# A change to a kernel

A Trainium2 kernel in raw Bass. Each change is traced through the code before it is run; then its result is given, and at the end why.

## The inputs

From the reference program:

~~~python
kernel_name = 'mk_prb_d2_jaxref_r8_2739e7'
~~~

The reference program's inputs, by name, type and shape:

~~~text
L0_attn_hidden_states: float32 [4, 512, 256]
L0_attn_w_qkv: float32 [768, 256]
L0_attn_b_qkv: float32 [768]
L0_attn_w_out: float32 [256, 256]
L0_attn_b_out: float32 [256]
L0_ffn_gate_weight: float32 [16, 256]
L0_ffn_w_gate: float32 [16, 256, 176]
L0_ffn_w_up: float32 [16, 256, 176]
L0_ffn_w_down: float32 [16, 176, 256]
L0_ffn_ws_gate: float32 [256, 352]
L0_ffn_ws_up: float32 [256, 352]
L0_ffn_ws_down: float32 [352, 256]
L1_attn_w_qkv: float32 [384, 256]
L1_attn_b_qkv: float32 [384]
L1_attn_w_out: float32 [256, 256]
L1_attn_b_out: float32 [256]
L1_ffn_W1: float32 [7, 256, 256]
L1_ffn_Wg: float32 [7, 256, 256]
L1_ffn_W2: float32 [7, 256, 256]
L1_ffn_Ws1: float32 [256, 256]
L1_ffn_Wsg: float32 [256, 256]
L1_ffn_Ws2: float32 [256, 256]
L1_ffn_gate_w: float32 [256, 7]
L1_ffn_gate_b: float32 [7]
L1_ffn_biases: float32 [7]
~~~

## The kernel

This version passes the check below. Parts that the changes do not touch are left out, as marked.

~~~python
import concourse.bass as bass
from concourse import mybir
from contextlib import ExitStack
P = 128
B, S, H = 4, 512, 256
T = B * S
TT = T // P
KH = H // P
QT = S // P
E0, TOP0, F0, FS0 = 16, 4, 176, 352
E1, TOP1, F1 = 7, 3, 256
NF0, G0 = 5, 5
NF1, G1 = 4, 4
WC = 2 * KH * P
WT = WC + H
WS = WT + P
NG, R, HD = 8, 4, 8
EPS = 1e-5
LN_COLS = 2 * (E0 + 1)
LN_COLS1 = 2 * (E1 + 1)
AW0 = KH * 3 * H + KH * H + KH * E0
AW1 = KH * (H + 2 * NG * HD) + KH * H + KH * (E1 + 1)
NSELQ = 2 * 4 * P
NSELK = 2 * NG * P
GATE_STEPS = 12
CF = P + 1 + E0 * E0 + E1 * E1 + R
BF = 6 + 3 + 2 * E1 + 2 * H
def program(nc, x_in, aw0_in, aw1_in, sel_in, ffn0_in, ffn1_in, const_in, bias_in, out):
# ... lines 29 to 31 left out
    with ctx:
# ... lines 33 to 40 left out
        wt = sb("wt", [P, T], f32r)
        raw = sb("raw", [P, NF0 * WS])
        awr = sb("awr", [P, max(2 * AW0, 2 * AW1 + NSELQ + NSELK)], f32r)
# ... lines 44 to 55 left out
        psum = ctx.enter_context(nc.psum_tensor("psum", [P, 8, 512], f32))
# ... lines 57 to 64 left out
        def carve(tensor):
            at = [0]
# ... lines 67 to 110 left out
        rec = tf(QT * R)
# ... lines 112 to 117 left out
        for nf in (NF0, NF1):
# ... lines 119 to 123 left out
        compared = [[work_f[:, a + i * n:a + (i + 1) * n] for i in range(2)]
# ... lines 125 to 127 left out
        s_raw, s_split, s_wh = sem("s_raw"), sem("s_split"), sem("s_wh")
        s_dve, s_xb, s_ve, s_rt = sem("s_dve"), sem("s_xb"), sem("s_ve"), sem("s_rt")
        s_xn, s_xnT, s_xh, s_xl = sem("s_xn"), sem("s_xnT"), sem("s_xh"), sem("s_xl")
        s_lg, s_ex, s_exd = sem("s_lg"), sem("s_ex"), sem("s_exd")
        s_gw, s_gt, s_wt = sem("s_gw"), sem("s_gt"), sem("s_wt")
        s_lc, s_g0, s_g1 = sem("s_lc"), sem("s_g0"), sem("s_g1")
        a_pj, a_hi, a_lo, a_vt, a_vx = sem("a_pj"), sem("a_hi"), sem("a_lo"), sem("a_vt"), sem("a_vx")
# ... lines 135 to 140 left out
        b_pj, b_kv, b_hi, b_lo, b_vt, b_va = (sem(n) for n in ("b_pj", "b_kv", "b_hi", "b_lo", "b_vt", "b_va"))
        b_sq, b_qs, b_sk, b_ks, b_sn, b_mx = (sem(n) for n in ("b_sq", "b_qs", "b_sk", "b_ks", "b_sn", "b_mx"))
        b_m1, b_m2, b_mt, b_qm, b_st, b_ex = (sem(n) for n in ("b_m1", "b_m2", "b_mt", "b_qm", "b_st", "b_ex"))
        b_km = sem("b_km")
        b_pv, b_ot, b_ox, b_rc, b_on, b_nt = (sem(n) for n in ("b_pv", "b_ot", "b_ox", "b_rc", "b_on", "b_nt"))
        b_nh, b_nl, b_o, b_y = (sem(n) for n in ("b_nh", "b_nl", "b_o", "b_y"))
        block = ctx.enter_context(nc.Block())
        SPLIT_A0 = 1
        SPLIT_F0 = SPLIT_A0
        SPLIT_A1 = SPLIT_F0 + G0 * NF0 + 1
# ... lines 151 to 158 stand in the diff
                sp.dma_start(x[:, b * QT:(b + 1) * QT, :],
                             x_in[b * S:(b + 1) * S, :].rearrange("(t p) h -> p t h", p=P)).then_inc(s_x[b], 16)
            sp.dma_start(const[:], const_in).then_inc(s_c, 16)
            sp.dma_start(bias[:], bias_in).then_inc(s_c, 16)
            sp.dma_start(raw[:, 0:AW0], aw0_in).then_inc(s_raw, 16)
            with sp.Fori(0, G0) as g:
                sp.wait_ge(s_split, g * NF0 + SPLIT_F0)
                sp.dma_start(raw[:], ffn0_in[bass.ts(g, P), :]).then_inc(s_raw, 16)
            sp.wait_ge(s_split, SPLIT_F0 + G0 * NF0)
            sp.dma_start(raw[:, 0:AW1], aw1_in).then_inc(s_raw, 16)
            sp.dma_start(raw[:, AW1:AW1 + NSELQ + NSELK], sel_in).then_inc(s_raw, 16)
            with sp.Fori(0, G1) as g:
                sp.wait_ge(s_split, g * NF1 + SPLIT_F1)
                sp.dma_start(raw[:, 0:NF1 * WS], ffn1_in[bass.ts(g, P), :]).then_inc(s_raw, 16)
            for b in range(B):
                sp.wait_ge(f_y[1], (G1 - 1) * B + b + 2)
# ... lines 175 to 178 left out
        def _(pool):
# ... lines 180 to 190 left out
            def add_bias(layer):
                pool.wait_ge(s_xn, (layer + 1) * TT)
                nc.gpsimd.tensor_tensor(x[:], x[:], bo[layer].unsqueeze(1).broadcast_to([P, TT, H]),
                                        ALU.add).then_inc(s_xb, 1)
            def split_tile(layer, f, wh):
                fw_hi, fw_lo = fw[layer]
                high(fw_hi[:, f, :], raw[:, f * WS:(f + 1) * WS]).then_inc(s_wh, 1)
                pool.wait_ge(s_wh, wh)
                nc.gpsimd.tensor_tensor(fw_lo[:, f, :], raw[:, f * WS:f * WS + WT],
                                        fw_hi[:, f, 0:WT].bitcast(f32), ALU.subtract).then_inc(s_split, 1)
# ... lines 201 to 208 left out
            for g in range(1, G0):
                pool.wait_ge(s_raw, g * 16 + 2 * 16)
                for f in range(NF0):
                    pool.wait_ge(f_dn[0], g * (B * NF0) + (f + 1 - NF0))
                    split_tile(0, f, g * NF0 + (1 + f + 1))
            pool.wait_ge(s_raw, (G0 + 3) * 16)
            high(awr[:, 0:AW1], raw[:, 0:AW1]).then_inc(s_wh, 1)
            pool.wait_ge(s_wh, 1 + G0 * NF0 + 1)
            high(awr[:, 2 * AW1:2 * AW1 + NSELQ + NSELK], raw[:, AW1:AW1 + NSELQ + NSELK])
            nc.gpsimd.tensor_tensor(awr[:, AW1:2 * AW1], raw[:, 0:AW1], awr[:, 0:AW1].bitcast(f32),
                                    ALU.subtract).then_inc(s_split, 1)
            for b in range(B):
                root(1, b)
            def key_copies(b, g):
                pool.wait_ge(b_ks, b * NG + (g + 1))
# ... lines 224 to 234 left out
            pool.wait_ge(s_raw, (G0 + 4) * 16)
# ... lines 236 to 241 left out
            for g in range(1, G1):
                pool.wait_ge(s_raw, g * 16 + (G0 + 4) * 16)
                for f in range(NF1):
                    pool.wait_ge(f_dn[1], g * (B * NF1) + (f + 1 - NF1))
                    split_tile(1, f, g * NF1 + (2 + G0 * NF0 + f + 1))
        @block.tensor
        def _(pe):
# ... lines 249 to 252 left out
            def tokens_t(layer, b):
                pe.wait_ge(s_xn, layer * TT + (b + 1) * QT)
                for k in range(KH):
                    for t in range(QT):
                        ins = nc.tensor.transpose(psum[:, xt_bank(layer, b, k), t * P:(t + 1) * P],
                                                  xn[:, b * QT + t, k * P:(k + 1) * P], ident)
                    ins.then_inc(s_xnT, 1)
            def logits(layer, b, o):
                gate_hi, gate_lo = (w0_hi[2], w0_lo[2]) if layer == 0 else (w1_hi[2], w1_lo[2])
                tok = slice(b * S, (b + 1) * S)
                for k in range(KH):
                    ins = mm3(o, gate_hi[k], gate_lo[k], xt_hi[:, k, tok], xt_lo[:, k, tok], k == 0, k == KH - 1)
                ins.then_inc(s_lg, 1)
# ... lines 266 to 272 left out
            def to_tokens(bank, y_hi, y_lo, w_hi, w_lo, first, last):
                for t in range(QT):
                    tok = slice(t * P, (t + 1) * P)
                    ins = mm3(psum[:, bank + t // 2, (t % 2) * H:(t % 2 + 1) * H], y_hi[:, tok], y_lo[:, tok],
                              w_hi, w_lo, first and t % 2 == 0, last and t % 2 == 1)
                return ins
# ... lines 279 to 288 stand in the diff
                rows = LN_COLS1 if layer else LN_COLS
                def up(j, g, g_off):
                    k, f = j // nf, j % nf
                    pe.wait_ge(s_split, g * nf + (split0 + f + 1 + g_off * nf))
                    if not (isinstance(g, int) and j < 2):
                        pe.wait_ge(h, g * nt + (j - 1 + g_off * nt))
                    tok = slice(k * S, (k + 1) * S)
                    for c in range(2):
                        for i in range(KH):
# ... lines 298 to 303 stand in the diff
                    k, f = j // nf, j % nf
                    pe.wait_ge(lo, g * nt + (j + 1))
                    if f == 0:
                        pe.wait_ge(yf, g * B + (k + 1))
                    to_tokens(6, h_hi[:, j % 4, :], h_lo[:, j % 4, :], fw_hi[:, f, WC:WT], fw_lo[:, f, WC:WT],
                              f == 0, f == nf - 1).then_inc(dn, 1)
                up(0, 0, 0)
                up(1, 0, 0)
                with pe.Fori(0, groups - 1) as g:
# ... lines 313 to 318 left out
                for j in range(nt):
                    if j + 2 < nt:
                        up(j + 2, groups - 1, 0)
# ... lines 322 to 333 left out
            def values_by_key0(b1):
# ... lines 335 to 340 left out
            def attention0(b, last):
                pe.wait_ge(a_lo, b * 4 + 4)
                for t in range(QT):
                    if t == 2:
                        pe.wait_ge(a_y, b + 1)
                    for i in range(KH):
                        q = slice(t * P, (t + 1) * P)
                        ins = mm3(psum[:, t, :], qk_hi[:, i, q], qk_lo[:, i, q], qk_hi[:, 2 + i, :],
                                  qk_lo[:, 2 + i, :], i == 0, i == KH - 1)
                    ins.then_inc(a_sc, 1)
# ... lines 351 to 359 stand in the diff
                if not last:
                    project0(4, 6, b + 1, 2)
# ... lines 362 to 367 left out
                if not last:
# ... lines 369 to 375 left out
            pe.wait_ge(s_split, SPLIT_A0)
            pe.wait_ge(s_xl, 4)
            project0(0, 4, 0, 0)
            tokens_t(0, B - 1)
            for b in range(B):
                if b % 2 == 0:
                    pe.wait_ge(s_xl, 6 + b)
                logits(0, b, psum[:, 4 + b, :])
# ... lines 384 to 388 left out
            pe.wait_ge(a_lo, 4)
            with pe.Fori(0, B - 1) as b:
# ... lines 391 to 399 stand in the diff
                    ins = mm3(o, w1_hi[0][:, i, n * P:(n + 1) * P], w1_lo[0][:, i, n * P:(n + 1) * P],
                              xt_hi[:, i, bass.ts(b1, S)], xt_lo[:, i, bass.ts(b1, S)], i == 0, i == KH - 1)
                ins.then_inc(b_pj, 1)
            def values_by_key(o):
                for t in range(QT):
                    ins = nc.tensor.transpose(o[:, t * P:(t + 1) * P], kv[:, t * P:(t + 1) * P], ident)
                ins.then_inc(b_vt, 1)
            def stack_q(g):
                nc.tensor.matmul(psum[:, 0, :], selq[:, 0, g % 4, :], qc_hi[:, g % NG // 4, :], start=True, stop=False)
                nc.tensor.matmul(psum[:, 0, :], selq[:, 1, g % 4, :], qc_lo[:, g % NG // 4, :],
                                 start=False, stop=True).then_inc(b_sq, 1)
            def stack_k(g):
                nc.tensor.matmul(psum[:, 0, :], selk[0:64, 0, g % NG, :], kc_hi[0:64, :], start=True, stop=False)
                nc.tensor.matmul(psum[:, 0, :], selk[0:64, 1, g % NG, :], kc_lo[0:64, :],
                                 start=False, stop=True).then_inc(b_sk, 1)
            def scores(b, g, i):
                if not (isinstance(b, int) and b * NG + g == 0 and i < 2):
# ... lines 417 to 428 left out
            def values(b, g, t):
# ... lines 430 to 432 left out
                if t == 0 and g == 0:
                    pe.wait_ge(b_va, b + 1)
# ... lines 435 to 449 left out
            TRANSPOSED = (0, 1, 3, 4, 8, 9, 12, 14)
            VALUED = (6, 10)
# ... lines 452 to 457 stand in the diff
                            pe.wait_ge(b_km, b * NG + (s + 1))
                    if front:
# ... lines 460 to 462 left out
                    if back:
                        if i in TRANSPOSED:
# ... lines 465 to 504 stand in the diff
                    maxima_t(b, s)
                if back:
                    values(b, s - 1, QT - 1)
            def sequence(b, last):
# ... lines 509 to 514 stand in the diff
                outputs_t(b, NG - 1)
# ... lines 516 to 551 stand in the diff
                        ins = nc.tensor.transpose(psum[:, 2 * b + k, t * P:(t + 1) * P],
                                                  on[:, b * QT + t, k * P:(k + 1) * P], ident)
                    ins.then_inc(b_nt, 1)
            for b in range(B):
                tok = slice(b * S, (b + 1) * S)
                pe.wait_ge(b_nl, 2 * b + 2)
                for i in range(KH):
# ... lines 559 to 566 stand in the diff
                return nc.scalar.copy(o, i)
            def high_parts(layer, b):
                for k in range(KH):
                    act.wait_ge(s_xnT, layer * 2 * B + b * KH + k + 1)
                    copy(xt_hi[:, k, b * S:(b + 1) * S], psum[:, xt_bank(layer, b, k), :]).then_inc(s_xh, 1)
# ... lines 572 to 576 left out
            def logits(layer, b, o):
                act.wait_ge(s_lg, layer * B + b + 1)
                copy(lt[layer][:, b, :], o).then_inc(s_lt, 1)
            def gating_exp(ne, count, n):
                act.wait_ge(s_ex, count)
                nc.scalar.activation(pr[:, 0:n, 0:ne], pr[:, 0:n, 0:ne], ACT.Exp).then_inc(s_exd, 1)
# ... lines 583 to 589 stand in the diff
                def group(g, norms):
                    for j in range(nt):
                        act.wait_ge(gu, g * nt + (j + 1))
                        nc.scalar.activation(sg[:, j % 2, :], psum[:, j % 2, :], ACT.Silu).then_inc(s, 1)
                        act.wait_ge(h, g * nt + (j + 1))
                        copy(h_hi[:, j % 4, :], hh[:, j % 2, :]).then_inc(hi, 1)
                        if norms and nf < j < nt - nf and j % nf == 3:
                            normalised(1, j // nf - 1)
                with act.Fori(0, groups - 1) as g:
                    group(g, False)
                group(groups - 1, layer == 0)
            for b in range(B):
# ... lines 602 to 608 stand in the diff
                for n in range(4):
                    act.wait_ge(a_pj, b1 * 6 + (n + 1))
                    nc.scalar.activation(qk_hi[:, n, :], psum[:, o0 + n, :], ACT.Identity, bias=bq0[:, n:n + 1]).then_inc(a_hi, 1)
            def values_projected(b1, o0):
                for n in (4, 5):
                    act.wait_ge(a_pj, b1 * 6 + (n + 1))
                    nc.scalar.activation(vt[:, n - 4, :], psum[:, o0 + n - 4, :], ACT.Identity, bias=bq0[:, n:n + 1]).then_inc(a_vt, 1)
            def values_by_key0(b1):
                for c in range(2):
                    act.wait_ge(a_vx, b1 * 2 + (c + 1))
                    copy(v_hi[:, 2 * c:2 * c + 2, :], psum[:, 6 + c, :].rearrange("p (t h) -> p t h", h=H)).then_inc(a_vh, 1)
            def attention0(b, last):
# ... lines 621 to 624 left out
                if not last:
                    projections(b + 1, 4)
                for t in range(QT):
                    act.wait_ge(a_pt, b * QT + (t + 1))
                    copy(p_hi[:, :, t * P:(t + 1) * P], psum[:, 4 + t, :].rearrange("p (c q) -> p c q", q=P)).then_inc(a_ph, 1)
                gating_exp(E0, b + 1, QT)
                if not last:
                    values_projected(b + 1, 2)
                for c in range(KH):
                    act.wait_ge(a_cx, b * 2 + (c + 1))
                    copy(c_hi[:, c, :], psum[:, c, :]).then_inc(a_ch, 1)
                if not last:
# ... lines 637 to 639 left out
            high_parts(0, B - 1)
            for b in range(B):
                logits(0, b, psum[:, 4 + b, :])
            values_projected(0, 4)
            values_by_key0(0)
            with act.Fori(0, B - 1) as b:
                attention0(b, False)
# ... lines 647 to 654 stand in the diff
                    nc.scalar.activation(kv[:], o, ACT.Identity, bias=bq1[:, 2:3]).then_inc(b_kv, 1)
                    nc.scalar.activation(kc_hi[:], o, ACT.Identity, bias=bq1[:, 2:3]).then_inc(b_hi, 1)
            def stack_q(b, g):
                act.wait_ge(b_sq, b * NG + (g + 1))
                copy(qs[g % 2], psum[:, 0, :]).then_inc(b_qs, 1)
            def stack_k(b, g):
                act.wait_ge(b_sk, b * NG + (g + 1))
                if g >= 1:
                    act.wait_ge(b_km, b * NG + g)
                nc.scalar.activation(ks, psum[:, 0, :], ACT.Identity, bias=kone).then_inc(b_ks, 1)
            def stage(b, s, last):
                back, stacks = s >= 1, not (last and s >= NG - 1)
                following = not last and s >= 1
                if last and s == NG:
                    gating_exp(E1, B + 1, TT)
                for t in range(QT):
                    if back:
                        g = s - 1
                        for h in range(2):
                            act.wait_ge(b_st, b * (2 * NG * QT) + ((g * QT + t) * 2 + h + 1))
                            if g * QT + t >= 2:
                                act.wait_ge(b_pv, b * (NG * QT) + (g * QT + t - 1))
                            nc.scalar.activation(pt[t % 2][:, 2 * h:2 * h + 2, :], psum[:, 3 + 2 * h:5 + 2 * h, :],
                                                 ACT.Exp, scale=float(HD) ** -0.5).then_inc(b_ex, 1)
                    if following and s == NG - 1:
                        if t == 0:
                            compact(2, b + 1, psum[:, 0, :])
                        if t == 1:
                            stack_q(b, s + 1)
                        if t == 2:
                            stack_k(b, s + 1)
                    elif stacks:
                        if t == 0:
                            stack_q(b, s + 1)
                        if t == 1:
                            stack_k(b, s + 1)
                        if t == 2 and following and s in (NG - 3, NG - 2):
                            compact(s - (NG - 3), b + 1, psum[:, 0, :])
                if back:
                    act.wait_ge(b_pv, b * (NG * QT) + s * QT)
                    if s >= 2:
                        act.wait_ge(b_ox, b * NG + (s - 1))
                    copy(ot[:], psum[:, 7, :]).then_inc(b_ot, 1)
# ... lines 698 to 715 stand in the diff
            for s in range(1, NG + 1):
                stage(B - 1, s, True)
            gating_weights(1)
            for n in range(2 * B):
                act.wait_ge(b_nt, n + 1)
                b, k = n // KH, n % KH
                copy(on_hi[:, k, b * S:(b + 1) * S], psum[:, n, :]).then_inc(b_nh, 1)
            feed_forward(1, NF1, G1)
        @block.vector
        def _(dve):
# ... lines 726 to 750 left out
            def low_parts(layer, b):
                for k in range(KH):
                    dve.wait_ge(s_xh, layer * 2 * B + b * KH + k + 1)
                    tok = slice(b * S, (b + 1) * S)
                    v.tensor_tensor(xt_lo[:, k, tok], psum[:, xt_bank(layer, b, k), :], xt_hi[:, k, tok].bitcast(f32),
                                    ALU.subtract).then_inc(s_xl, 1)
            def take_logits(layer, ne):
# ... lines 758 to 762 left out
                logits = psum[:, 4:8, :].rearrange("p b (t e) -> p (b t) e", e=P)[:, :, 0:ne]
                if layer == 0:
                    v.tensor_copy(lg[:, :, 0:ne], logits).then_inc(s_lc, 1)
                else:
                    v.tensor_tensor(lg[:, :, 0:ne], logits, gate_b.unsqueeze(1).broadcast_to([P, TT, ne]),
                                    ALU.add).then_inc(s_lc, 1)
                dve.wait_ge(s_lc, layer + 1)
            def gating(layer, ne, top, count, tiles, n, chain, base):
                step = [0]
                assert layer == 1 or n == QT
# ... lines 773 to 776 left out
                ne1 = ne + 1
                l, p, rk = lg[:, tiles, 0:ne], pr[:, 0:n, 0:ne], rank[:, 0:n, 0:ne]
                if layer == 0:
                    l = rank[:, QT:2 * QT, 0:ne]
                sm5, sm6, sm7 = (rs[:, i, 0:n] for i in (5, 6, 7))
                col = lambda c: c.unsqueeze(2).broadcast_to([P, n, ne])
                def exponents():
                    if layer == 0:
# ... lines 785 to 791 stand in the diff
                    then(v.tensor_tensor(p, p, col(sm7), ALU.mult))
                    ca, cb = (c[:, 0:n * ne * ne].rearrange("p (t a b) -> p t a b", a=ne, b=ne) for c in compared[layer])
                    if layer == 1:
                        then(v.tensor_tensor(l, p, route_b.unsqueeze(1).broadcast_to([P, n, ne]), ALU.add))
                    low = (low0, low1)[layer].rearrange("p (a b) -> p a b", b=ne).unsqueeze(1).broadcast_to([P, n, ne, ne])
                    other = l.unsqueeze(2).broadcast_to([P, n, ne, ne])
                    own = l.unsqueeze(3).broadcast_to([P, n, ne, ne])
                    v.tensor_tensor(ca, other, own, ALU.is_gt)
# ... lines 800 to 805 stand in the diff
                    if layer == 1:
                        then(v.reduce_sum(sm6, p, AX.X))
                        then(v.reciprocal(sm7, sm6))
                        then(v.tensor_tensor(p, p, col(sm7), ALU.mult))
                    g = gw[:, 0:TT * 2 * ne1].rearrange("p (t c) -> p t c", c=2 * ne1)[:, tiles, :]
# ... lines 811 to 817 stand in the diff
            def feed_forward(layer, nf, groups):
                gu, s, sp_, h, hi, lo, dn, yf = (q[layer] for q in (f_gu, f_s, f_p, f_h, f_hi, f_lo, f_dn, f_y))
                nt = B * nf
                v.memset(rs[:, 7, 0:1], 0.0).then_inc(yf, 1)
                def add_outputs(g, k):
                    dve.wait_ge(dn, g * nt + (k + 1) * nf)
                    add_to_tokens(slice(k % B * QT, (k % B + 1) * QT), 6).then_inc(yf, 1)
                def group(g, first, norms):
                    for j in range(nt):
                        dve.wait_ge(s, g * nt + (j + 1))
                        v.tensor_tensor(su[:, j % 2, :], sg[:, j % 2, :], psum[:, 2 + j % 2, :], ALU.mult).then_inc(sp_, 1)
                        dve.wait_ge(sp_, g * nt + (j + 1))
                        v.tensor_tensor(hh[:, j % 2, :], su[:, j % 2, :], psum[:, 4 + j % 2, :], ALU.mult).then_inc(h, 1)
                        if j % nf == 1 and (j > nf or not first):
                            add_outputs(g, j // nf - 1)
                        dve.wait_ge(hi, g * nt + (j + 1))
                        v.tensor_tensor(h_lo[:, j % 4, :], hh[:, j % 2, :], h_hi[:, j % 4, :].bitcast(f32),
                                        ALU.subtract).then_inc(lo, 1)
                        if norms and j > nf and j % nf == 2:
                            moments(1, j // nf - 1)
                            root(1, j // nf - 1)
                group(0, True, False)
                with dve.Fori(1, groups - 1) as g:
                    group(g, False, False)
                group(groups - 1, False, layer == 0)
                if layer == 0:
                    low_parts(1, 0)
                add_outputs(groups - 1, B - 1)
# ... lines 846 to 851 stand in the diff
                    dve.wait_ge(a_hi, b1 * 4 + (n + 1))
                    v.scalar_tensor_tensor(out=qk_lo[:, n, :], in0=psum[:, o0 + n, :], scalar=bq0[:, n:n + 1],
                                           in1=qk_hi[:, n, :].bitcast(f32), op0=ALU.add, op1=ALU.subtract).then_inc(a_lo, 1)
            for b in range(B):
                dve.wait_ge(s_x[b], 16)
# ... lines 857 to 870 stand in the diff
            take_logits(0, E0)
            def values_by_key0(b1):
                for c in range(2):
                    dve.wait_ge(a_vh, b1 * 2 + (c + 1))
                    v.tensor_tensor(v_lo[:, 2 * c:2 * c + 2, :], psum[:, 6 + c, :].rearrange("p (t h) -> p t h", h=H),
                                    v_hi[:, 2 * c:2 * c + 2, :].bitcast(f32), ALU.subtract).then_inc(a_vl, 1)
            def attention0(b, last):
# ... lines 878 to 882 left out
                for t in range(QT):
                    dve.wait_ge(a_e, b * QT + (t + 1))
                    v.reciprocal(sm[:, 3, t:t + 1], sm[:, 2, t:t + 1]).then_inc(a_r, 1)
                    dve.wait_ge(a_r, b * QT + (t + 1))
# ... lines 887 to 906 stand in the diff
            values_by_key0(0)
            dve.wait_ge(s_xb, 1)
            with dve.Fori(0, B - 1) as b:
# ... lines 910 to 924 stand in the diff
                else:
                    v.tensor_tensor(kc_lo[:], kv[:], kc_hi[:].bitcast(f32), ALU.subtract).then_inc(b_lo, 1)
            def values_by_key(b1, o):
                dve.wait_ge(b_vt, b1 + 1)
                v.tensor_copy(va[:, :, :, 0:HD], o.rearrange("p (t c) -> p t c", c=P)[:, :, 64:128]
                              .rearrange("p t (g d) -> p t g d", d=HD)).then_inc(b_va, 1)
            def normalise(b, g):
                dve.wait_ge(b_ox, b * NG + (g + 1))
                o = psum[:, 0, :].rearrange("p (q c) -> p q c", c=32)
                v.reciprocal(rec[:].unsqueeze(2), o[:, :, HD:HD + 1]).then_inc(b_rc, 1)
                dve.wait_ge(b_rc, b * NG + (g + 1))
                v.tensor_tensor(on[:, bass.ts(b, QT), g * 32:(g + 1) * 32].rearrange("p t (r d) -> p t r d", d=HD),
                                o[:, :, 0:HD].rearrange("p (t r) d -> p t r d", r=R),
                                rec[:].rearrange("p (t r) -> p t r", r=R).unsqueeze(3).broadcast_to([P, QT, R, HD]),
                                ALU.mult).then_inc(b_on, 1)
# ... lines 940 to 958 stand in the diff
                    if s >= 1:
                        dve.wait_ge(b_mt, b * NG + s)
                    m = mx[:, s % 2, :].unsqueeze(2)
                    z = mz[:].rearrange("p t r c -> p (t r) c")
                    v.tensor_scalar(z[:, :, 24:25], m, -1.0, None, ALU.mult).then_inc(b_m1, 1)
                    dve.wait_ge(b_m1, b * NG + (s + 1))
                    v.scalar_tensor_tensor(out=z[:, :, 25:26], in0=m, scalar=-1.0, in1=z[:, :, 24:25].bitcast(f32),
# ... lines 966 to 979 stand in the diff
                normalise(b, NG - 1)
                values_by_key(b + 1, psum[:, 0, :])
            for s in range(1, NG + 1):
                stage(B - 1, s, True)
            normalise(B - 1, NG - 1)
            for n in range(2 * B):
                dve.wait_ge(b_nh, n + 1)
                b, k = n // KH, n % KH
                v.tensor_tensor(on_lo[:, k, b * S:(b + 1) * S], psum[:, n, :], on_hi[:, k, b * S:(b + 1) * S].bitcast(f32),
                                ALU.subtract).then_inc(b_nl, 1)
            dve.wait_ge(s_xb, 2)
            for b in range(B):
                dve.wait_ge(b_o, b + 1)
                add_to_tokens(slice(b * QT, (b + 1) * QT), 2 * b).then_inc(b_y, 1)
            feed_forward(1, NF1, G1)
# ... lines 995 to 1068 left out
~~~

## The check

Each version is built for the chip and then run in the instruction-level simulator with its race detector on. The run must end, and the outputs must be finite and agree with the reference within bounds. A version can fail by a data race, a semaphore race, a deadlock, NaN or inf, wrong values, a read of memory that it has not written, or a refusal by the build. The simulator fills memory that was never written with NaN and refuses most reads of bytes that still belong to an earlier tile.

## Change 1, to the kernel above

~~~diff
--- before.py
+++ after.py
@@ -151,8 +151,10 @@
         SPLIT_F1 = SPLIT_A1
         def xt_bank(layer, b, k):
             return 2 * k + b if layer == 1 and b < 2 else 2 * b + k
-        def outputs_at(s, following):
-            return 13 if following and s in (NG - 3, NG - 2, NG - 1) else 10
+        def turns(s, following):
+            if following and s == NG - 1:
+                return {"project": 2, "stack_q": 5, "stack_k": 9, "outputs": 12}
+            return {"stack_q": 2, "stack_k": 5, "outputs": 9, "project": 11}
         @block.sync
         def _(sp):
             for b in range(B):
@@ -279,10 +281,10 @@
             def gating_transposes(layer, cols):
                 pe.wait_ge(s_gw, B + layer)
                 for t in range(TT):
-                    ins = nc.tensor.transpose(psum[:, 4 + t // 4, (t % 4) * P:(t % 4 + 1) * P],
+                    ins = nc.tensor.transpose(psum[:, 4 - layer + t // 4, (t % 4) * P:(t % 4 + 1) * P],
                                               gw[:, t * cols:t * cols + P].bitcast(f32), ident)
                 ins.then_inc(s_gt, 1)
-            def feed_forward(layer, nf, groups, split0):
+            def feed_forward(layer, nf, groups, split0, free):
                 gu, h, lo, dn, yf = (s[layer] for s in (f_gu, f_h, f_lo, f_dn, f_y))
                 fw_hi, fw_lo = fw[layer]
                 nt = B * nf
@@ -298,6 +300,9 @@
                             col = (c * KH + i) * P
                             mm3(psum[:, 2 * c + j % 2, :], fw_hi[:, f, col:col + P], fw_lo[:, f, col:col + P],
                                 xt_hi[:, i, tok], xt_lo[:, i, tok], i == 0, i == KH - 1)
+                    if isinstance(g, int) and j == 0:
+                        pe.wait_ge(s_wt, layer + 1)
+                        free()
                     nc.tensor.matmul(psum[:, 4 + j % 2, :], fw_hi[0:rows, f, WT:WS], wt[0:rows, tok],
                                      start=True, stop=True).then_inc(gu, 1)
                 def down(j, g):
@@ -351,9 +356,10 @@
                 pe.wait_ge(a_vl, b * 2 + 2)
                 if not last:
                     project0(0, 4, b + 1, 4)
-                    pe.wait_ge(a_lo, b * 4 + 8)
                 for t in range(QT):
                     pe.wait_ge(a_p, b * QT + (t + 1))
+                    if not last:
+                        pe.wait_ge(a_lo, b * 4 + (5 + t))
                     for c in range(QT):
                         ins = nc.tensor.transpose(psum[:, 4 + t, c * P:(c + 1) * P], prob[:, t, c * P:(c + 1) * P], ident)
                     ins.then_inc(a_pt, 1)
@@ -391,9 +397,8 @@
                 attention0(b, False)
             attention0(B - 1, True)
             gating_transposes(0, LN_COLS)
-            pe.wait_ge(s_wt, 1)
             pe.wait_ge(a_y, B + 1)
-            feed_forward(0, NF0, G0, SPLIT_F0)
+            feed_forward(0, NF0, G0, SPLIT_F0, lambda: None)
             NP, NQ = NG * QT * R, NG * QT
             def project(n, b1, o):
                 for i in range(KH):
@@ -452,6 +457,7 @@
             def stage(b, s, last):
                 front, back, stacks = not (last and s == NG), s >= 1, not (last and s >= NG - 1)
                 following = not last and s >= 1
+                turn = turns(s, following)
                 for i in range(QT * R):
                     if i == 0:
                         if front:
@@ -465,40 +471,38 @@
                             scores_t(b, s - 1, TRANSPOSED.index(i))
                         if i in VALUED:
                             values(b, s - 1, VALUED.index(i))
-                    if i == 2:
-                        if s == 1:
-                            pe.wait_ge(b_on, b * NG + 1)
-                        if following and s == NG - 1:
-                            project(2, b + 1, psum[:, 0, :])
-                        elif stacks:
-                            if s == 0:
-                                pe.wait_ge(b_ks, 1)
-                            stack_q(s + 1)
-                    if i == 7:
-                        if following and s == NG - 1:
+                    projects = following and s >= NG - 3
+                    if i == 2 and s == 1:
+                        pe.wait_ge(b_on, b * NG + 1)
+                    if i == turn["project"] and projects:
+                        if s < NG - 1:
+                            pe.wait_ge(b_on, b * NG + s)
+                        project((s - (NG - 3)) % 3, b + 1, psum[:, 0, :])
+                    if i == turn["stack_q"] and stacks:
+                        if s == 0:
+                            pe.wait_ge(b_ks, 1)
+                        if projects and s == NG - 1:
                             pe.wait_ge(b_hi, b * 3 + 6)
-                            stack_q(s + 1)
-                        elif stacks:
-                            pe.wait_ge(b_qs, b * NG + (s + 2))
-                            stack_k(s + 1)
-                    if i == 11:
-                        if following and s == NG - 1:
-                            pe.wait_ge(b_qs, b * NG + (s + 2))
+                        stack_q(s + 1)
+                    if i == turn["stack_k"] and stacks:
+                        pe.wait_ge(b_qs, b * NG + (s + 2))
+                        if projects and s == NG - 1:
                             pe.wait_ge(b_lo, b * 3 + 6)
-                            stack_k(s + 1)
-                        elif following and s in (NG - 3, NG - 2):
-                            pe.wait_ge(b_ks, b * NG + (s + 2))
-                            project(s - (NG - 3), b + 1, psum[:, 0, :])
-                    if i == outputs_at(s, following) and s >= 2:
-                        if following and s in (NG - 3, NG - 2):
-                            pe.wait_ge(b_lo, b * 3 + (s - (NG - 3) + 4))
-                        elif stacks:
+                        stack_k(s + 1)
+                    if i == turn["outputs"] and s >= 2:
+                        if stacks:
                             pe.wait_ge(b_ks, b * NG + (s + 2))
                         outputs_t(b, s - 2)
+                    if s == 0 and i in (3, 6, 9, 12):
+                        n = (3, 6, 9, 12).index(i)
+                        pe.wait_ge(s_xl, 2 * B + (6 if n < 2 else 8))
+                        logits(1, n, psum[:, 4 + n, :])
                 if back:
                     values(b, s - 1, 2)
                 if front:
-                    if s >= 2:
+                    if following and s in (NG - 3, NG - 2):
+                        pe.wait_ge(b_lo, b * 3 + (s - (NG - 3) + 4))
+                    elif s >= 2:
                         pe.wait_ge(b_on, b * NG + s)
                     else:
                         pe.wait_ge(b_ks, b * NG + (s + 2))
@@ -509,6 +513,7 @@
                 for s in range(1, NG + 1):
                     stage(b, s, last)
                 if last:
+                    gating_transposes(1, LN_COLS1)
                     pe.wait_ge(b_on, b * NG + NG)
                 else:
                     pe.wait_ge(b_qm, b * NG + (NG + 1))
@@ -516,36 +521,32 @@
                 if not last:
                     pe.wait_ge(b_on, b * NG + (NG + 1))
                     values_by_key(psum[:, 0, :])
-            for b in range(1, B - 1):
-                tokens_t(1, b)
+            tokens_t(1, 1)
+            tokens_t(1, 2)
             pe.wait_ge(s_split, SPLIT_A1)
+            pe.wait_ge(s_xl, 2 * B + 2)
+            project(2, 0, psum[:, 0, :])
+            project(0, 0, psum[:, 2, :])
             pe.wait_ge(s_xl, 2 * B + 4)
-            for n in range(3):
-                project(n, 0, psum[:, 1 + n, :])
-            tokens_t(1, B - 1)
-            pe.wait_ge(s_xl, 2 * B + 6)
-            logits(1, 0, psum[:, 4, :])
+            project(1, 0, psum[:, 1, :])
+            pe.wait_ge(b_lo, 1)
+            stack_k(0)
+            pe.wait_ge(b_kv, 1)
+            values_by_key(psum[:, 3, :])
+            pe.wait_ge(b_ks, 1)
             pe.wait_ge(b_lo, 3)
             stack_q(0)
-            logits(1, 1, psum[:, 5, :])
+            tokens_t(1, B - 1)
             pe.wait_ge(b_qs, 1)
-            stack_k(0)
-            pe.wait_ge(b_kv, 1)
-            values_by_key(psum[:, 1, :])
-            pe.wait_ge(s_xl, 2 * B + 8)
-            logits(1, 2, psum[:, 6, :])
-            logits(1, 3, psum[:, 7, :])
+            stage(0, 0, False)
             logits_by_token(1)
-            pe.wait_ge(b_va, 1)
-            stage(0, 0, False)
             pe.wait_ge(s_lc, 2)
             with pe.Fori(0, B - 1) as b:
                 sequence(b, False)
             sequence(B - 1, True)
-            gating_transposes(1, LN_COLS1)
             pe.wait_ge(b_on, B * NG + 1)
             for b in range(B):
-                if b == 2:
+                if b == 1:
                     pe.wait_ge(s_wt, 2)
                 for k in range(KH):
                     for t in range(QT):
@@ -559,8 +560,8 @@
                     ins = to_tokens(2 * b, on_hi[:, i, tok], on_lo[:, i, tok], w1_hi[1][:, i, :], w1_lo[1][:, i, :],
                                     i == 0, i == KH - 1)
                 ins.then_inc(b_o, 1)
-            pe.wait_ge(b_y, B)
-            feed_forward(1, NF1, G1, SPLIT_F1)
+            pe.wait_ge(b_y, 2)
+            feed_forward(1, NF1, G1, SPLIT_F1, lambda: pe.wait_ge(b_y, B))
         @block.scalar
         def _(act):
             def copy(o, i):
@@ -583,7 +584,7 @@
             def gating_weights(layer):
                 act.wait_ge(s_gt, layer + 1)
                 rows = LN_COLS1 if layer else LN_COLS
-                copy(wt[0:rows, :].rearrange("p (a b) -> p a b", a=B), psum[0:rows, 4:8, :]).then_inc(s_wt, 1)
+                copy(wt[0:rows, :].rearrange("p (a b) -> p a b", a=B), psum[0:rows, 4 - layer:8 - layer, :]).then_inc(s_wt, 1)
             def feed_forward(layer, nf, groups):
                 gu, s, h, hi = (q[layer] for q in (f_gu, f_s, f_h, f_hi))
                 nt = B * nf
@@ -602,7 +603,7 @@
                 normalised(0, b)
                 if b >= 1:
                     high_parts(0, b - 1)
-                if b == 1:
+                if b == 2:
                     act.wait_ge(s_raw, 16)
                     copy(awr[:, 0:AW0], raw[:, 0:AW0]).then_inc(s_wh, 1)
             def projections(b1, o0):
@@ -647,8 +648,8 @@
             attention0(B - 1, True)
             gating_weights(0)
             feed_forward(0, NF0, G0)
-            def compact(n, b1, o):
-                act.wait_ge(b_pj, b1 * 3 + (n + 1))
+            def compact(n, b1, o, at=None):
+                act.wait_ge(b_pj, b1 * 3 + ((n if at is None else at) + 1))
                 if n < 2:
                     nc.scalar.activation(qc_hi[:, n, :], o, ACT.Identity, bias=bq1[:, n:n + 1]).then_inc(b_hi, 1)
                 else:
@@ -698,18 +699,19 @@
             high_parts(1, 0)
             normalised(1, B - 2)
             high_parts(1, 1)
+            compact(2, 0, psum[:, 0, :], 0)
+            compact(0, 0, psum[:, 2, :], 1)
+            high_parts(1, 2)
             normalised(1, B - 1)
-            high_parts(1, 2)
-            for n in range(3):
-                compact(n, 0, psum[:, 1 + n, :])
+            stack_k(0, 0)
+            compact(1, 0, psum[:, 1, :], 2)
+            stack_q(0, 0)
             high_parts(1, 3)
+            stack_q(0, 1)
             logits(1, 0, psum[:, 4, :])
-            stack_q(0, 0)
-            logits(1, 1, psum[:, 5, :])
-            stack_k(0, 0)
-            logits(1, 2, psum[:, 6, :])
-            logits(1, 3, psum[:, 7, :])
-            stage(0, 0, False)
+            stack_k(0, 1)
+            for b in range(1, B):
+                logits(1, b, psum[:, 4 + b, :])
             with act.Fori(0, B - 1) as b:
                 for s in range(1, NG + 1):
                     stage(b, s, False)
@@ -785,7 +787,7 @@
                         then(v.tensor_copy(l, lg[:, tiles, 0:ne]))
                     then(v.reduce_max(sm5, l, AX.X))
                     v.tensor_tensor(p, l, col(sm5), ALU.subtract).then_inc(s_ex, 1)
-                def weights():
+                def comparisons():
                     dve.wait_ge(s_exd, count)
                     then(v.reduce_sum(sm6, p, AX.X))
                     then(v.reciprocal(sm7, sm6))
@@ -800,6 +802,8 @@
                     then(v.tensor_tensor(cb, other, own, ALU.is_equal))
                     then(v.tensor_tensor(cb, cb, low, ALU.mult))
                     then(v.tensor_tensor(ca, ca, cb, ALU.add))
+                def weights():
+                    ca = compared[layer][0][:, 0:n * ne * ne].rearrange("p (t a b) -> p t a b", a=ne, b=ne)
                     then(v.tensor_reduce(rk, ca, AX.X, ALU.add))
                     then(v.tensor_scalar(rk, rk, float(top), None, ALU.is_lt))
                     then(v.tensor_tensor(p, p, rk, ALU.mult))
@@ -811,7 +815,7 @@
                     then(v.tensor_scalar(g[:, :, 0:ne], p, 1.0, None, ALU.mult))
                     v.tensor_tensor(g[:, :, ne1:ne1 + ne], p, g[:, :, 0:ne].bitcast(f32), ALU.subtract).then_inc(s_gw, 1)
                     return step[0]
-                return exponents, weights
+                return exponents, comparisons, weights
             def add_to_tokens(tiles, bank):
                 return v.tensor_tensor(x[:, tiles, :], x[:, tiles, :],
                                        psum[:, bank:bank + 2, :].rearrange("p c (t h) -> p (c t) h", h=H), ALU.add)
@@ -846,6 +850,7 @@
                 if layer == 0:
                     dve.wait_ge(yf, groups * B + 1)
                     moments(1, B - 1)
+                    low_parts(1, 1)
                     root(1, B - 1)
             def projections(b1, o0):
                 for n in range(4):
@@ -857,14 +862,13 @@
                 moments(0, b)
                 if b >= 1:
                     root(0, b - 1)
-                if b >= 2:
-                    low_parts(0, b - 2)
-                if b == 2:
-                    dve.wait_ge(s_wh, 1)
-                    v.tensor_tensor(awr[:, AW0:2 * AW0], raw[:, 0:AW0], awr[:, 0:AW0].bitcast(f32),
-                                    ALU.subtract).then_inc(s_split, 1)
+            low_parts(0, 0)
             root(0, B - 1)
-            low_parts(0, B - 2)
+            low_parts(0, 1)
+            dve.wait_ge(s_wh, 1)
+            v.tensor_tensor(awr[:, AW0:2 * AW0], raw[:, 0:AW0], awr[:, 0:AW0].bitcast(f32),
+                            ALU.subtract).then_inc(s_split, 1)
+            low_parts(0, 2)
             dve.wait_ge(s_c, 32)
             projections(0, 0)
             low_parts(0, B - 1)
@@ -887,20 +891,21 @@
                     v.tensor_scalar(prob[:, t, :], prob[:, t, :], sm[:, 3, t:t + 1], None, ALU.mult).then_inc(a_p, 1)
                 if not last:
                     projections(b + 1, 4)
-                exponents, weights = gating(0, E0, TOP0, b + 1, bass.ts(b, QT), QT, s_g0, b * GATE_STEPS)
+                exponents, comparisons, weights = gating(0, E0, TOP0, b + 1, bass.ts(b, QT), QT, s_g0, b * GATE_STEPS)
                 exponents()
                 for t in range(QT):
                     dve.wait_ge(a_ph, b * QT + (t + 1))
                     q = slice(t * P, (t + 1) * P)
                     v.tensor_tensor(p_lo[:, :, q], psum[:, 4 + t, :].rearrange("p (c q) -> p c q", q=P),
                                     p_hi[:, :, q].bitcast(f32), ALU.subtract).then_inc(a_pl, 1)
-                steps = weights()
-                assert steps == GATE_STEPS, steps
+                comparisons()
                 for c in range(KH):
                     dve.wait_ge(a_ch, b * 2 + (c + 1))
                     v.tensor_tensor(c_lo[:, c, :], psum[:, c, :], c_hi[:, c, :].bitcast(f32), ALU.subtract).then_inc(a_cl, 1)
                 if not last:
                     values_by_key0(b + 1)
+                steps = weights()
+                assert steps == GATE_STEPS, steps
                 dve.wait_ge(a_o, b + 1)
                 add_to_tokens(bass.ts(b, QT), 2).then_inc(a_y, 1)
             v.memset(sm[:, 3, 0:1], 0.0).then_inc(a_y, 1)
@@ -910,15 +915,13 @@
                 attention0(b, False)
             attention0(B - 1, True)
             feed_forward(0, NF0, G0)
-            for b in range(1, B - 1):
-                low_parts(1, b)
             def clear():
                 then(v.memset(va[:], 0.0))
                 v.memset(va[:, :, :, HD:HD + 1], 1.0)
                 then(v.memset(mz[:].bitcast(mybir.dt.uint32), 0))
             NP = NG * QT * R
-            def compact(n, b1, o):
-                dve.wait_ge(b_hi, b1 * 3 + (n + 1))
+            def compact(n, b1, o, at=None):
+                dve.wait_ge(b_hi, b1 * 3 + ((n if at is None else at) + 1))
                 if n < 2:
                     v.scalar_tensor_tensor(out=qc_lo[:, n, :], in0=o, scalar=bq1[:, n:n + 1],
                                            in1=qc_hi[:, n, :].bitcast(f32), op0=ALU.add, op1=ALU.subtract).then_inc(b_lo, 1)
@@ -940,19 +943,20 @@
             def stage(b, s, last):
                 front, following = not (last and s == NG), not last and s >= 1
                 if not front:
-                    exponents, weights = gating(1, E1, TOP1, B + 1, slice(0, TT), TT, s_g1, 0)
+                    exponents, comparisons, weights = gating(1, E1, TOP1, B + 1, slice(0, TT), TT, s_g1, 0)
                     exponents()
+                    comparisons()
                     weights()
-                out_at = outputs_at(s, following) + 1
+                turn = turns(s, following)
                 for i in range(QT * R):
                     if front:
                         dve.wait_ge(b_sn, b * NP + (s * QT * R + i + 1))
                         v.reduce_max(mx[:, s % 2, i:i + 1], psum[:, 1 + i % 2, :], AX.X).then_inc(b_mx, 1)
-                    if following and i == 4 and s == NG - 1:
+                    if following and i == turn["project"] + 2 and s == NG - 1:
                         compact(2, b + 1, psum[:, 0, :])
-                    if following and i == 12 and s in (NG - 3, NG - 2):
+                    if following and i == turn["project"] + 2 and s in (NG - 3, NG - 2):
                         compact(s - (NG - 3), b + 1, psum[:, 0, :])
-                    if i == out_at and s >= 2:
+                    if i == turn["outputs"] + 1 and s >= 2:
                         normalise(b, s - 2)
                 if front:
                     dve.wait_ge(b_mx, b * NP + (s + 1) * QT * R)
@@ -966,14 +970,16 @@
                                            op0=ALU.mult, op1=ALU.subtract).then_inc(b_m2, 1)
                     dve.wait_ge(b_mt, b * NG + (s + 1))
                     v.tensor_tensor(qm[s % 2], psum[:, 0, :], qs[s % 2].bitcast(f32), ALU.add).then_inc(b_qm, 1)
-            for n in range(3):
-                compact(n, 0, psum[:, 1 + n, :])
+            compact(2, 0, psum[:, 0, :], 0)
+            compact(0, 0, psum[:, 2, :], 1)
+            clear()
+            compact(1, 0, psum[:, 1, :], 2)
+            v.memset(rec[:], 0.0).then_inc(b_on, 1)
+            values_by_key(0, psum[:, 3, :])
+            low_parts(1, B - 2)
             low_parts(1, B - 1)
-            v.memset(rec[:], 0.0).then_inc(b_on, 1)
-            clear()
-            values_by_key(0, psum[:, 1, :])
+            stage(0, 0, False)
             take_logits(1, E1)
-            stage(0, 0, False)
             with dve.Fori(0, B - 1) as b:
                 for s in range(1, NG + 1):
                     stage(b, s, False)
~~~

### Trace

1. The diff in order:
- `outputs_at` becomes `turns(s, following)`: stage positions for bank 0 work.
- `gating_transposes`/`gating_weights`: banks `4 - layer`, so 3..6 for layer 1.
- PE `feed_forward` gains `free`; the `s_wt` wait moves to `up`, j == 0.
- `attention0`: the `a_lo` wait is split per t.
- PE `stage`: bank 0 work rescheduled, new flag `projects`, logits inside stage 0.
- `gating_transposes(1)` moves into the last `sequence`.
- Layer 1 prologue reordered on PE, ACT and DVE (banks 0, 2, 1, 3); `compact` gets `at`.
- `on` transposes wait `s_wt` at b == 1; the ff1 start waits `b_y` 2.
- Layer 0 prologue: ACT split at b == 2, DVE `low_parts` later.
- `gating` is divided into `comparisons` and `weights`.

2. Layer 0 prologue. Could DVE `low_parts(0, 0)` before `root(0, B - 1)` deadlock? It needs ACT `high_parts(0, 0)`, issued at b = 1, before `normalised(0, 3)`. `low_parts(0, 1)` needs b = 2, and so does `s_wh` 1. PE waits `s_split` 1 and `s_xl` 4; neither depends on the fourth tile. No cycle.

3. `attention0`: does transpose t overwrite a projection in bank 4+t? DVE `projections(b + 1, 4)` reads bank 4+n and gives `a_lo` = b*4+5+n; PE waits `b * 4 + (5 + t)`. t = 0 waits for 5, t = 3 for 8. Each bank is released by its own count.

4. `weights()` now runs after the c_lo and v_lo writes, so `ca` must survive them. Where `compared` lies in `work_f` is left out. The name `ca` is rebuilt from `compared[layer][0]` with the same extent, and `step` is shared by the closures, so the 12 steps remain.

5. ff0: `up(0)` writes banks 0 and 2 before `s_wt` 1. ACT reads 4:8 there, and the bank 4 write follows the wait. For ff1, `b_y` 2 frees banks 0..3, and `free()` waits for `b_y` 4 before bank 4.

6. Layer 1 prologue. `xt_bank` gives b=0 banks 0,2; b=1 banks 1,3; b=2 banks 4,5; b=3 banks 6,7. `s_xl` 2B+2 frees 0 and 2, 2B+4 frees 1 and 3. `b_pj` goes 1, 2, 3 for n = 2, 0, 1, matching `at` 0, 1, 2. `stack_k(0)` on bank 0 follows `b_lo` 1, itself after both ACT reads. `stack_q(0)` follows `b_ks` 1. The first scores use banks 1 and 2, released by `b_lo` 3. Could ACT stall? `stack_k(0, 0)` needs PE `stack_k(0)`, needing only `compact(2)`; `high_parts(1, 3)` needs `tokens_t(1, 3)`, which sits behind `stack_q(0)`, whose inputs ACT has already supplied. The order runs through.

7. Stage 0: logits at i = 3, 6, 9, 12 write banks 4..7; `s_xl` 2B+6 and 2B+8 cover the earlier readers. `stack_q(1)` at 2 and `stack_k(1)` at 5 match ACT's calls `stack_q(0, 1)` and `stack_k(0, 1)`.

8. Stage s = 5, b = 0, following. Turns: stack_q 2, stack_k 5, outputs 9, project 11. At 11 PE waits `b_on` >= 5. The memset gave 1 and `normalise(0, g)` gives g+2, so `normalise(0, 3)` gives 5. DVE runs it at i = 10 (`turn["outputs"] + 1`). The end waits `b_lo` 4, given by compact at 13. Stage 6 is the same with 6 and 5. Stage 7: project 2, stack_q 5 after `b_hi` 6, stack_k 9 after `b_lo` 6, outputs 12 after `b_ks` 9. ACT compacts at t = 0 and stacks at t = 1, 2; the scores_t turns it needs (0,1,3,4,8,9) come before each PE wait. These three stages hold.

9. The last trip, s = NG = 8, for b < B-1: `sequence` runs `for s in range(1, NG + 1)`. There `following = not last and s >= 1` is True. Is `projects` False? `projects = following and s >= NG - 3` is 8 >= 5, True. `turns(8, True)` falls to the second dictionary, as 8 != 7, so `turn["project"]` is 11. The condition `i == turn["project"] and projects` holds, so PE executes `project((8 - 5) % 3, b + 1, psum[:, 0, :])`, a fourth projection with n = 0. The old code projected only for 5, 6 and 7.

10. What orders this write into bank 0? `if s < NG - 1: pe.wait_ge(b_on, ...)` is skipped, as 8 < 7 is false. Bank 0 was written at i = 9 by `outputs_t(b, 6)`. DVE handles it at its i = 10, after reduce 10: `normalise(b, 6)` waits `b_ox`, then reads `psum[:, 0, :]` by `reciprocal` and `tensor_tensor`, incrementing `b_on` to b*NG+8. PE waits for that value only after the i loop, in `elif s >= 2`. Between 9 and 11 there are value and score instructions. The score waits are partly left out, but any wait for maxima up to reduce 10 is still met before DVE begins normalise, and reduce 11 needs PE's own scores 11. `TRANSPOSED` and `VALUED` do not contain 11. Nothing orders the matmul write after the DVE reads.

11. This is a PE write against a DVE read in one bank and its quadrants. The Trainium skill's page "PSUM — Partial Sum Buffer" says that such overlap raises `PSUM_COLLISION` and that the hardware does not arbitrate; separate engines need a semaphore. Instruction order on PE gives nothing towards DVE.

12. Further effect: `b_pj` is 3 after the prologue, 6 after stage 7 of b = 0, and 7 after the extra one. For b = 1, s = 5, ACT waits b_pj >= 2*3+1 = 7, already met, so compact may read bank 0 before its projection. That is a second race, met later. No wait asks for more than the counts give, so this is not first a deadlock.

13. Remaining places: `gating_transposes(1)` uses 3..6 while bank 7 keeps the value sums; the last `values` comes ahead of it. The `on` transposes for b = 0 use banks 0,1; b = 1 waits `s_wt` 2 before bank 3.

14. Weighing: the moved prologue and the new bank numbers close. The extra project of stage 8 is certain to be issued in the first `Fori` trip and has no order against `normalise(b, 6)`. `% 3` keeps the index legal, so the build gives no error. The race detector is expected to report bank 0 before wrong values are compared.

Verdict before the run: it fails with a data race (chance of passing: 4 in 100).

### Result

The version failed with a data race.

~~~text
PsumBankConflict: PSUM bank conflict (core 0): DVE READ(psum) and the earlier PE WRITE(psum) both use PSUM bank 0, partitions 0-31, and nothing orders them: the earlier instruction is PE instruction #3718 and engine DVE is only synchronized with PE instructions through #3707.
Prior Instruction I-3407 :  PE Matmult out=[dt.float32@psum_set:[[4096, 128], [1, 512]]] in=[dt.float32r@xt_hi_set:R[PE_tmp_2934][[4096, 128], [1, 512]], dt.float32r@awr_set+1696:[[5664, 128], [1, 128]]] start_tensor_calc=False stop_tensor_calc=True tile_size=(128, 128) tile_position=(0, 0)  update:S[b_pj]++1
Current Instruction I-8282 : DVE Reciprocal wait:S[b_ox]>=R[DVE_tmp_8144] out=[dt.float32@work_f_set+6176:[[7760, 128], [1, 16]]] in=[dt.float32@psum_set+8:[[4096, 128], [32, 16]]]  update:S[b_rc]++1
~~~

## Trying a fix

Steps 9 and 10 found this fault: PE #3718 is the extra `project` at `i == 11` of stage NG, and DVE, synchronized only through #3707, is in the `reciprocal` of `normalise(b, 6)`. The repair must bound `projects` above, since a wait would leave `b_pj` miscounted.

~~~diff
--- before.py
+++ after.py
@@ -472,5 +472,5 @@
                         if i in VALUED:
                             values(b, s - 1, VALUED.index(i))
-                    projects = following and s >= NG - 3
+                    projects = following and s in (NG - 3, NG - 2, NG - 1)
                     if i == 2 and s == 1:
                         pe.wait_ge(b_on, b * NG + 1)
~~~

Stage NG now issues no projection, so bank 0 goes from `outputs_t(b, 6)` to `normalise(b, 6)` and then to `maxima_t` behind `b_on`. `b_pj` rises by three per trip, as ACT's `compact` expects. The remaining risk lies in code the first message may have hidden: later trips, `gating_transposes(1)` on banks 3 to 6, and the early start of layer 1's `feed_forward`. Their printed waits appear sufficient, so a pass is likely. Chance of passing: 87 in 100.

The patched version passed the check.

The run confirms the cause: the patched line changes the program only at stage NG, and the reported pair is gone. The later trips and layer 1's tail also passed; the patched version was not run on a chip. It cures the fault, since it removes a write and adds no wait, and it gives up nothing of the change. The bound could equally stand in the condition `if i == turn["project"] and projects:`.

## Why change 1 failed

The deciding rule is in the Trainium skill's page "PSUM — Partial Sum Buffer": two engines on one bank and quadrant need a semaphore between them. Before the change, the explicit cases for stages NG - 3, NG - 2 and NG - 1 kept any projection out of stage NG. On a chip the overlap can raise `PSUM_COLLISION`, and the projection can overwrite data still to be normalised (not run).

The trace in hindsight. The forecast was right. Step 9 decided it by evaluating the flag at s = 8; steps 10 and 11 found the pair that the message names.

Two details are false. Step 2 says of `s_split` 1 and `s_xl` 4 that "neither depends on the fourth tile". DVE issues `low_parts(0, 1)` and the split only after `moments(0, 3)` and `root(0, B - 1)`, so both counts come behind the fourth tile on DVE. No cycle was reported for the patched version, which keeps this order. In step 6, PE `stack_k(0)` is called "needing only `compact(2)`". It also stands behind `pe.wait_ge(s_xl, 2 * B + 4)` and `project(1, ...)`. DVE gives that count without waiting for `stack_k(0)`, so the conclusion holds.

Step 12's second fault (`b_pj` at 7, already meeting `2 * 3 + 1` for b = 1, s = 5) recounts correctly. It did not show in a run, and the patched version lacks it, with three increments per trip. Step 4 left the place of `compared` open, and step 10 rested partly on left-out score waits. The message settles step 10, and the pass of the patched version leaves step 4 without a reported fault in the simulator.

To carry over. When separate stage cases are merged into one range condition, evaluate it at the loop's last stage as well, and check that any call it newly admits still has its bank wait and its place in the semaphore counts.
